# A change to a kernel

A Trainium2 kernel in raw Bass. Each change is traced through the code before it is run; then its result is given, and at the end why.

## The inputs

The reference program's inputs, by name, type and shape:

~~~text
x: float32 [4, 1024, 256]
ctx_1024: float32 [4, 64, 256]
itok_BxS_8_8191: int32 [4, 1024]
itok_BxS2_1_8191: int32 [4, 64]
mask_BxSxS2_if1: int32 [4, 1024, 64]
mask_Bx1xSxS2_bf0: bool [4, 1, 1024, 64]
L0_attn_Wq: float32 [256, 64]
L0_attn_Wk: float32 [256, 64]
L0_attn_Wv: float32 [256, 64]
L0_attn_Wo: float32 [64, 256]
L0_attn_bo: float32 [256]
L0_attn_Wg: float32 [256, 1]
L0_attn_bg: float32 [1]
L0_attn_decay_param: float32 [1]
L0_xattn_W_q: float32 [256, 256]
L0_xattn_W_k: float32 [256, 256]
L0_xattn_W_v: float32 [256, 256]
L0_xattn_W_o: float32 [256, 256]
L0_ffn_w12: float32 [8, 512, 256]
L0_ffn_w3: float32 [8, 256, 256]
L0_ffn_shared_w1: float32 [1024, 256]
L0_ffn_shared_w2: float32 [1024, 256]
L0_ffn_shared_w3: float32 [256, 1024]
L0_ffn_router_w: float32 [8, 256]
L0_ffn_expert_bias: float32 [8]
L1_attn_global_token: float32 [1, 1, 256]
L1_attn_qkv_w: float32 [768, 256]
L1_attn_proj_w: float32 [256, 256]
L1_attn_proj_b: float32 [256]
L1_xattn_Wq: float32 [256, 256]
L1_xattn_bq: float32 [256]
L1_xattn_Wk: float32 [256, 256]
L1_xattn_bk: float32 [256]
L1_xattn_Wv: float32 [256, 256]
L1_xattn_bv: float32 [256]
L1_xattn_Wo: float32 [256, 256]
L1_xattn_bo: float32 [256]
L1_ffn_w1: float32 [1024, 256]
L1_ffn_b1: float32 [1024]
L1_ffn_w2: float32 [256, 1024]
L1_ffn_b2: float32 [256]
~~~

## The kernel

This version passes the check below. Parts that the changes do not touch are left out, as marked.

~~~python
from contextlib import ExitStack
import concourse.bass as bass
from concourse import mybir
P = 128
F32 = mybir.dt.float32
F32R = mybir.dt.float32r
BF16 = mybir.dt.bfloat16
F16 = mybir.dt.float16
FP8 = mybir.dt.float8e4
I32 = mybir.dt.int32
ALU = mybir.AluOpType
ACT = mybir.ActivationFunctionType
AX = mybir.AxisListType
B, S, D = 4, 1024, 256
T = B * S
G = 512
NG = T // G
SUB = G // P
KC = D // P
M = 64
CH = S // P
NH, HD = 16, 16
S2 = 64
HID = 256
NE = 8
NS = 4
NB = NS + NE
H1 = 1024
EPS = 1e-5
NEG = -1e30
N1 = S + 1
KT = CH + 1
class Pools:
# ... lines 34 to 42 left out
    def settle(self, eng):
        eng.sem_inc(self.settled, 1)
# ... lines 45 to 47 left out
    def sb(self, name, shape, dt=F32):
        return self.ctx.enter_context(self.nc.sbuf_tensor(f"{self.prefix}_{name}", shape, dt))
    def psum(self, name, shape, dt=F32):
        return self.ctx.enter_context(self.nc.psum_tensor(f"{self.prefix}_{name}", shape, dt))
    def sem(self, name, from_one=True):
        self.sems.append(self.nc.alloc_semaphore(f"{self.prefix}_{name}"))
# ... lines 54 to 56 left out
    def pair(self, name, from_one=True):
        return [self.sem(f"{name}{p}", from_one) for p in range(2)]
# ... lines 59 to 131 left out
        at = pl.sb("at", [P, B, P])
# ... lines 133 to 162 left out
        def _(sp):
            sp.dma_start(wqk[:], w_qk).then_inc(consts, 16)
            sp.dma_start(wkvg[:], w_kvg).then_inc(consts, 16)
            sp.dma_start(wo[:], w_o).then_inc(consts, 16)
            sp.dma_start(bg[:], b_g).then_inc(consts, 16)
            sp.dma_start(dpar[:], decay_param).then_inc(consts, 16)
            sp.dma_start(idn[:], ident).then_inc(consts, 16)
            def turn(c, j, p):
                sp.wait_ge(x_used, 1 + c + 1)
                for k in range(KC):
                    sp.dma_start(xt[:, p, k], xT_v[:, k, :, bass.ds(c * P, P)]).then_inc(loaded[p], 16)
                sp.dma_start(xr[:, p], x_v[bass.ds(c * P, P)]).then_inc(loaded[p], 16)
            in_pairs(sp, CH, turn)
        @block.gpsimd
        def _(pool):
            norm.gpsimd_start(pool)
            in_pairs(pool, CH, lambda c, j, p: norm.gpsimd(pool, c))
        @block.scalar
        def _(act):
            act.wait_ge(consts, 97)
            act.activation(dsig[:], dpar[:], ACT.Sigmoid).then_inc(sig_done, 1)
            def turn(c, j, p):
                act.wait_ge(projected, 1 + c * 4 + 1)
                act.wait_ge(a_ready, 1 + c)
                act.activation(qT[:], ps_q[0:M, :], ACT.Copy).then_inc(q_copied, 1)
                act.wait_ge(projected, 1 + c * 4 + 2)
                act.activation(kT[:], ps_k[0:M, :], ACT.Copy).then_inc(k_copied, 1)
                act.wait_ge(projected, 1 + c * 4 + 4)
                act.activation(gate[:], ps_g, ACT.Sigmoid, bias=bg[:, 0:1]).then_inc(gate_done, 1)
                act.wait_ge(o_ready, 1 + c + 1)
                act.wait_ge(y_ready, 1 + c)
                act.activation(oT[0:M, :], ps_o[0:M, :], ACT.Copy).then_inc(o_copied, 1)
                act.wait_ge(out_done, 1 + c + 1)
                act.dma_start(out_v[bass.ds(c * P, P)], yout[:, p]).then_inc(stored[p], 16)
            in_pairs(act, CH, turn)
            for p in range(2):
                act.wait_ge(stored[p], 1 + 16 * (CH // 2) + 16)
        @block.vector
        def _(dve):
            dve.sem_inc(x_used, 2)
            for p in range(2):
                dve.sem_inc(stored[p], 16)
            dve.memset(ones[:], 1.0).then_inc(ones_set, 1)
            dve.memset(dpow[:], 0.0).then_inc(ones_set, 1)
            dve.memset(state[:], 0.0).then_inc(state_set, 1)
            dve.memset(oT[M:M + 1, :], 1.0).then_inc(state_set, 1)
            dve.wait_ge(sig_done, 2)
            dve.tensor_scalar(dec[:], dsig[:], 0.999 - 0.9, 0.9, ALU.mult, ALU.add).then_inc(dec_done, 1)
            dve.wait_ge(dec_done, 2)
            dve.wait_ge(ones_set, 3)
            dve.tensor_scalar(dfull[:], ones[:], dec[:, 0:1], None, ALU.mult).then_inc(dfull_done, 1)
            dve.wait_ge(dfull_done, 2)
            dve.tensor_tensor_scan(tri[:], dfull[:], idn[:], 0.0, ALU.mult, ALU.add).then_inc(table_done, 1)
            dve.tensor_tensor_scan(dpow[:], dfull[0:M, :], dpow[:], 1.0, ALU.mult, ALU.add).then_inc(table_done, 1)
            dve.wait_ge(table_done, 3)
            dve.wait_ge(state_set, 3)
            def turn(c, j, p):
                dve.wait_ge(q_copied, 1 + c + 1)
                dve.wait_ge(o_ready, 1 + c)
                dve.tensor_tensor(qdT[:].rearrange("m (b t) -> m b t", b=B), qT[:].rearrange("m (b t) -> m b t", b=B),
                                  dpow[:, None, :].to_broadcast([M, B, P]), ALU.mult).then_inc(qd_copied, 1)
                dve.wait_ge(projected, 1 + c * 4 + 3)
                dve.wait_ge(s_ready, 1 + c)
                dve.tensor_scalar(kd[:], ps_kv[:, :, 0:M], tri[:, P - 1:P], None, ALU.mult).then_inc(kd_done, 1)
                dve.wait_ge(gate_done, 1 + c + 1)
                dve.tensor_tensor(gate2[:], gate[:], gate[:], ALU.mult).then_inc(gate2_done, 1)
                dve.wait_ge(gate2_done, 1 + c + 1)
                dve.tensor_tensor(gv[:], ps_kv[:, :, M:2 * M], gate2[:].to_broadcast([P, B, M]),
                                  ALU.mult).then_inc(gv_done, 1)
                dve.wait_ge(a_ready, 1 + c + 1)
                dve.tensor_tensor(at[:], ps_a[:], tri[:, None, :].to_broadcast([P, B, P]), ALU.mult).then_inc(a_masked, 1)
                dve.wait_ge(s_ready, 1 + c + 1)
                dve.wait_ge(o_ready, 1 + c + 1)
                dve.scalar_tensor_tensor(state[:], state[:], dpow[:, P - 1:P], ps_s, ALU.mult, ALU.add).then_inc(s_updated, 1)
                for h in range(2):
                    dve.wait_ge(y_ready, 1 + c + 1)
                    dve.tensor_tensor(rows[:, 2 * h:2 * h + 2], xr[:, p, 2 * h:2 * h + 2], ps_y[:, 2 * h:2 * h + 2],
                                      ALU.add).then_inc(added, 1)
                dve.wait_ge(added, 1 + c * 2 + 2)
                dve.sem_inc(x_used, 1)
                norm.vector_stats(dve, c, rows)
                dve.wait_ge(stored[p], 1 + j * 16 + 16)
                norm.vector_scale(dve, c, yout[:, p], rows).then_inc(out_done, 1)
            in_pairs(dve, CH, turn)
# ... lines 247 to 389 left out
            def turn(g, j, p, before, end):
                if first:
                    if before == 2:
                        sp.wait_ge(added, 1 + g * 2 - 2)
                        pl.settle(sp)
                    sp.dma_start(xb[:, p], x_v[:, bass.ds(g * SUB, SUB)]).then_inc(x_again[p], 16)
                if before == 2:
                    store(g - 2, p)
                if type(g) is not int or g + 2 < NG:
                    if first:
                        sp.wait_ge(x_turned, 1 + g * 2 + 2)
                        pl.settle(sp)
                        sp.wait_ge(pos_done, 1 + g + 1)
                        pl.settle(sp)
                    else:
                        sp.wait_ge(xb_done, 1 + g + 1)
                        pl.settle(sp)
                    sp.wait_ge(pen_done, 1 + g + 1)
                    pl.settle(sp)
                    load(g + 2, p)
# ... lines 410 to 415 left out
        def _(pool):
            norm.gpsimd_start(pool)
            pool.wait_ge(consts, 1 + n_consts)
            def penalty(g, j, p):
                pool.wait_ge(loaded[p], 1 + j * n_loads + n_loads)
                pl.settle(pool)
                if first:
                    pool.tensor_scalar(pen[:, p], mk[:, p], 0.0, -3e38, ALU.is_equal, ALU.mult).then_inc(pen_half, 1)
                    pool.wait_ge(pen_half, 1 + g + 1)
                    pl.settle(pool)
                    pool.tensor_scalar(pen[:, p], pen[:, p], 1e3, 1.0, ALU.mult, ALU.mult).then_inc(pen_done, 1)
                else:
                    pool.tensor_scalar(pen[:, p], mk[:, p], -3e38, 1e3, ALU.mult, ALU.mult).then_inc(pen_done, 1)
            def divide(t, s):
                pool.wait_ge(den_done, 1 + t + 1)
                pool.tensor_tensor(e[:, s], e[:, s], rden[:, s].to_broadcast([P, NH, S2]), ALU.mult).then_inc(divided, 1)
            penalty(0, 0, 0)
            def turn(g, j, p, before, end):
                for s in range(SUB):
                    t = g * SUB + s
                    pool.wait_ge(topped, 1 + t + 1)
                    pool.tensor_tensor(e[:, s], e[:, s], top[:, s].to_broadcast([P, NH, S2]),
                                       ALU.subtract).then_inc(shifted, 1)
                    if s or before:
                        divide(t - 1, (s - 1) % SUB)
                    if s == 1 and before == 2:
                        norm.gpsimd(pool, g - 2)
                    if s == 1 and not first:
                        if before == 2:
                            pool.wait_ge(added, 1 + g * 2 - 2)
                        pool.tensor_tensor(xb[:, p], xr[:, p], bo[:, None, :].to_broadcast([P, SUB, D]), ALU.add).then_inc(xb_done, 1)
                if before:
                    pool.wait_ge(masked, 1 + g * SUB)
                if not end:
                    penalty(g + 1, j + p, 1 - p)
            peeled_pairs(pool, NG, turn)
            divide(NG * SUB - 1, SUB - 1)
            for g in (NG - 2, NG - 1):
                norm.gpsimd(pool, g)
# ... lines 455 to 486 left out
            def turn(g, j, p, before, end):
                for s in range(SUB):
                    act.wait_ge(shifted, 1 + g * SUB + (s + 1))
                    act.activation(e[:, s], e[:, s], ACT.Exp).then_inc(exped, 1)
                    if s >= 2:
                        copy_turned(g, s - 2, p, before)
                    elif before:
                        copy_turned(g - 1, s + 2, 1 - p)
                    if s == 1 and not end:
                        copy_rows(g + 1)
                    if s == 2 and not end:
                        if first:
                            copy_positions(g + 1, j + p, 1 - p)
                        copy_queries(g + 1, 1 - p)
                    if s == 3 and before:
                        copy_outputs(g - 1)
# ... lines 503 to 560 left out
            def turn(g, j, p, before, end):
                dve.wait_ge(pen_done, 1 + g + 1)
                for s in range(SUB):
                    t = g * SUB + s
                    dve.wait_ge(s_ready, 1 + t + 1)
                    if before:
                        dve.wait_ge(e_turned, 1 + t * 2 - 6)
                    dve.tensor_tensor(e[:, s], ps_s[s % 2][:].rearrange("p c (h k) -> p (c h) k", k=S2),
                                      pen[:, p, None, s, :].to_broadcast([P, NH, S2]), ALU.add).then_inc(masked, 1)
                    dve.wait_ge(masked, 1 + t + 1)
                    dve.tensor_reduce(top[:, s], e[:, s], axis=AX.X, op=ALU.max).then_inc(topped, 1)
                    if s or before:
                        finish(t - 1, (s - 1) % SUB)
                    if s == 0 and before == 2:
                        add_rows(g - 2, j - 1, p)
                    if s == 1 and p == 1:
                        if before == 2:
                            dve.wait_ge(o_ready, 1 + g * 2 - 2)
                        dve.tensor_copy(vnow[:], vblk[:, bass.ds(j, 1)][:, 0] if type(j) is not int else vblk[:, j]).then_inc(v_now, 1)
                    if s == 2 and before == 2:
                        scale_rows(g - 2, j - 1, p)
# ... lines 582 to 656 left out
            def turn(g, j, p, before, end):
                for s in range(SUB):
                    if s < SUB - 1:
                        scores(g, j, s + 1, p, before)
                    elif not end:
                        scores(g + 1, j + p, 0, 1 - p, 1)
                    if s >= 2:
                        turn_e(g, s - 2, before)
                    elif before:
                        turn_e(g - 1, s + 2)
                    if s == 0 and before == 2:
                        project(g - 2)
                    if s == 1 and not end:
                        if before == 2:
                            pe.wait_ge(added, 1 + g * 2 - 2)
                        turn_rows(g + 1, j + p, 1 - p)
                    if s == 2 and not end:
                        queries(g + 1)
                    if s == 3 and before:
                        if not end:
                            pe.wait_ge(q_copied, 1 + g * 2 + 4)
                        products(g - 1, j - 1 + p, 1 - p)
# ... lines 679 to 685 left out
def routed_feed_forward(nc, x, x_out, w_up, w_down, w_router, b_expert, before, ident):
    with ExitStack() as ctx:
# ... lines 688 to 709 left out
        NW = KC * 2 * HID + KC * D
# ... lines 711 to 723 left out
        NU = NB * KC
        NY = 1 + NE
        n_consts = 16 * 4
        w_in = pl.pair("w_in")
        SPLIT = ((0, 0), (0, 1), (1, 0))
# ... lines 729 to 737 left out
        def _(sp):
            for dst, src in ((idn, ident), (wr, w_router), (lower, before)):
                sp.dma_start(dst[:], src).then_inc(consts, 16)
            sp.dma_start(be[:], b_expert.to_broadcast([P, NE])).then_inc(consts, 16)
            def load(g, p):
                sp.dma_start(xr[:, p], x_v[:, bass.ds(g * SUB, SUB)]).then_inc(loaded[p], 16)
            def store(g, p):
                sp.wait_ge(out_done, 1 + g + 1)
                pl.settle(sp)
                sp.dma_start(out_v[:, bass.ds(g * SUB, SUB)], yout[:, p]).then_inc(stored[p], 16)
            for p in range(2):
                load(p, p)
            for i in range(NB):
                if i >= 2:
                    sp.wait_ge(w_split, 1 + i - 1)
                sp.dma_start(up_in[i % 2], w_up[:, i]).then_inc(w_in[i % 2], 16)
                sp.dma_start(down_in[i % 2], w_down[:, i]).then_inc(w_in[i % 2], 16)
            def turn(g, j, p, before, end):
                if before:
                    store(g - 1, 1 - p)
                if type(g) is not int or g + 2 < NG:
                    sp.wait_ge(x_used, 1 + g + 1)
                    pl.settle(sp)
                    load(g + 2, p)
            peeled_pairs(sp, NG, turn)
            store(NG - 1, 1)
            for p in range(2):
                sp.wait_ge(stored[p], 1 + 16 * (NG // 2))
        @block.gpsimd
        def _(pool):
            norm.gpsimd_start(pool)
            in_pairs(pool, NG, lambda g, j, p: norm.gpsimd(pool, g))
        @block.scalar
        def _(act):
            def high_of_weights(i):
                act.wait_ge(w_in[i % 2], 1 + (i // 2 + 1) * 32)
                act.activation(w12[0][:, i], up_in[i % 2], ACT.Copy).then_inc(w_high, 1)
                act.activation(w3[0][:, i], down_in[i % 2], ACT.Copy).then_inc(w_high, 1)
            def round_hidden(g, u):
                act.wait_ge(h_done, 1 + g * NU + (u + 1))
                act.wait_ge(h_used, 1 + g * NU + max(0, u - 2))
                act.activation(hS[0][:, u % 3], hT[:, u % 2], ACT.Copy).then_inc(high_done, 1)
            def copy_rows(g):
                if type(g) is not int or g:
                    act.wait_ge(h_ready, 1 + g * NU)
                    act.wait_ge(x_split, 1 + g * KC)
                for k in range(KC):
                    act.wait_ge(x_turned, 1 + g * KC + (k + 1))
                    act.activation(xT[:, k], ps_h[0][:, k], ACT.Copy).then_inc(x_copied, 1)
                    act.activation(xS[0][:, k], ps_h[0][:, k], ACT.Copy).then_inc(x_copied, 1)
            def turn(g, j, p, before, end):
                act.wait_ge(gates_done, 1 + g)
                act.wait_ge(r_ready, 1 + g + 1)
                act.activation(score[:], ps_h[1][:, 0, 0:SUB * NE].rearrange("p (t e) -> p t e", e=NE),
                               ACT.Sigmoid).then_inc(scored, 1)
                for u in range(NU):
                    act.wait_ge(h_ready, 1 + g * NU + (u + 1))
                    act.wait_ge(h_done, 1 + (g * NU + (u - 1) if u else g * NU))
                    act.activation(silu[:, u % 2], ps_h[u % 2][:, 0], ACT.Silu).then_inc(silu_done, 1)
                    if u:
                        round_hidden(g, u - 1)
                    if not before and u % KC == 0 and u // KC + 2 < NB:
                        high_of_weights(u // KC + 2)
                round_hidden(g, NU - 1)
                if not end:
                    copy_rows(g + 1)
            high_of_weights(0)
            copy_rows(0)
            high_of_weights(1)
            peeled_pairs(act, NG, turn)
# ... lines 808 to 870 left out
            def turn(g, j, p, before, end):
                for u in range(NU):
                    dve.wait_ge(silu_done, 1 + g * NU + (u + 1))
                    dve.wait_ge(low_done, 1 + g * NU + max(0, u - 1))
                    dve.tensor_tensor(hT[:, u % 2], silu[:, u % 2], ps_h[u % 2][:, 1], ALU.mult).then_inc(h_done, 1)
                    if u:
                        rest_of(g, u - 1)
                    if u == 1 and before:
                        last_sums(g - 1, 1 - p)
                    if u == 3 and before:
                        scale(g - 1, j - 1 + p, 1 - p)
                    if u == 5:
                        choose(g)
                    if not before and u % KC == 0 and u // KC + 2 < NB:
                        low_of_weights(u // KC + 2)
                    if u >= 3 and sum_of(u - 3)[2]:
                        add(g, p, sum_of(u - 3)[0])
                rest_of(g, NU - 1)
                if not end:
                    rest_of_rows(g + 1)
# ... lines 891 to 951 left out
def quantized_feed_forward(nc, x, x_out, w_up, b_up, w_down, b_down, ident):
    with ExitStack() as ctx:
        pl = Pools(nc, ctx, "fq")
        NU = H1 // P
# ... lines 956 to 971 left out
        NB_H = 4
# ... lines 973 to 980 left out
        SPLIT = ((0, 0), (0, 1), (1, 0))
# ... lines 982 to 986 left out
        def _(sp):
            for dst, src in ((idn, ident), (w1, w_up), (w2, w_down), (b1, b_up)):
                sp.dma_start(dst[:], src).then_inc(consts, 16)
            sp.dma_start(b2[:], b_down.to_broadcast([P, D])).then_inc(consts, 16)
            def load(g, p):
                sp.dma_start(xr[:, p], x_v[:, bass.ds(g * SUB, SUB)]).then_inc(loaded[p], 16)
            for p in range(2):
                load(p, p)
            def turn(g, j, p, before, end):
                if type(g) is not int or g + 2 < NG:
                    sp.wait_ge(x_used, 1 + g + 1)
                    pl.settle(sp)
                    load(g + 2, p)
                sp.wait_ge(out_done, 1 + g + 1)
                pl.settle(sp)
                sp.dma_start(out_v[:, bass.ds(g * SUB, SUB)], yout[:, p]).then_inc(stored[p], 16)
            peeled_pairs(sp, NG, turn)
            for p in range(2):
                sp.wait_ge(stored[p], 1 + 16 * (NG // 2))
        @block.gpsimd
        def _(pool):
            norm.gpsimd_start(pool)
            in_pairs(pool, NG, lambda g, j, p: norm.gpsimd(pool, g))
        @block.scalar
        def _(act):
            act.wait_ge(consts, 1 + n_consts)
            act.activation(w1S[0][:], w1[:], ACT.Copy).then_inc(w1_high, 1)
            def copy_rows(g):
                for k in range(KC):
                    act.wait_ge(x_turned, 1 + g * KC + (k + 1))
                    act.activation(xS[0][:, k], ps_x[:, k], ACT.Copy).then_inc(x_copied, 1)
            copy_rows(0)
            def turn(g, j, p, before, end):
                if before == 2:
                    act.wait_ge(y_ready, 1 + g * 2 - 2)
                for u in range(NU):
                    act.wait_ge(h_ready, 1 + g * NU + (u + 1))
                    pl.settle(act)
                    act.activation(hq[:, p, u], ps_h[:, u % NB_H], ACT.Relu, bias=b1[:, u:u + 1], saturate=False).then_inc(h_done, 1)
                if not end:
                    copy_rows(g + 1)
            peeled_pairs(act, NG, turn)
        @block.vector
        def _(dve):
            dve.wait_ge(consts, 1 + n_consts)
            dve.tensor_copy(w2q[:], w2[:], saturate=False).then_inc(w2_done, 1)
            dve.tensor_copy(b2q[:], b2[:]).then_inc(b2_done, 1)
            dve.wait_ge(b2_done, 2)
            dve.wait_ge(w1_high, 2)
            dve.tensor_tensor(w1S[1][:], w1[:], w1S[0][:].bitcast(F32), ALU.subtract).then_inc(w1_split, 1)
            def rest_of_rows(g):
                for k in range(KC):
                    dve.wait_ge(x_copied, 1 + g * KC + (k + 1))
                    dve.tensor_tensor(xS[1][:, k], ps_x[:, k], xS[0][:, k].bitcast(F32), ALU.subtract).then_inc(x_split, 1)
            rest_of_rows(0)
            def turn(g, j, p, before, end):
                if not end:
                    rest_of_rows(g + 1)
                for h in range(2):
                    dve.wait_ge(y_ready, 1 + g * 2 + (h + 1))
                    dve.tensor_tensor(zq[:, 2 * h:2 * h + 2], ps_y[:, 2 * h:2 * h + 2], b2q[:, None, :].to_broadcast([P, 2, D]),
                                      ALU.add).then_inc(z_done, 1)
                dve.wait_ge(z_done, 1 + g * 2 + 2)
                dve.wait_ge(out_done, 1 + g)
                dve.tensor_tensor(rows[:], xr[:, p], zq[:], ALU.add).then_inc(added, 1)
                dve.wait_ge(added, 1 + g + 1)
                dve.sem_inc(x_used, 1)
                norm.vector_stats(dve, g, rows)
                dve.wait_ge(stored[p], 1 + j * 16)
                norm.vector_scale(dve, g, yout[:, p], rows).then_inc(out_done, 1)
            peeled_pairs(dve, NG, turn)
        @block.tensor
        def _(pe):
            pe.wait_ge(consts, 1 + n_consts)
            pe.wait_ge(w2_done, 2)
            def turn_rows(g, j, p):
                pe.wait_ge(loaded[p], 1 + j * 16 + 16)
                for k in range(KC):
                    for t in range(SUB):
                        last = pe.transpose(ps_x[:, k, t * P:(t + 1) * P], xr[:, p, t, k * P:(k + 1) * P], idn[:])
                    last.then_inc(x_turned, 1)
            turn_rows(0, 0, 0)
            pe.wait_ge(w1_split, 2)
            def turn(g, j, p, before, end):
                pe.wait_ge(x_split, 1 + g * KC + KC)
                for u in range(NU):
                    pe.wait_ge(h_done, 1 + g * NU + max(0, u + 1 - NB_H))
                    for k in range(KC):
                        for n, (a, b) in enumerate(SPLIT):
                            last = pe.matmul(ps_h[:, u % NB_H], w1S[a][:, k, u * P:(u + 1) * P], xS[b][:, k],
                                             start=k == 0 and n == 0, stop=k == KC - 1 and n == 2)
                    last.then_inc(h_ready, 1)
                if not end:
                    turn_rows(g + 1, j + p, 1 - p)
                pe.wait_ge(h_done, 1 + g * NU + NU)
                pe.wait_ge(z_done, 1 + g * 2)
                pl.settle(pe)
                for h in range(2):
                    for t in (2 * h, 2 * h + 1):
                        for u in range(NU):
                            last = pe.matmul(ps_y[:, t], hq[:, p, u, t * P:(t + 1) * P], w2q[:, u], start=u == 0, stop=u == NU - 1)
                    last.then_inc(y_ready, 1)
            peeled_pairs(pe, NG, turn)
def self_attention_inputs(nc, x, global_token, w_q, w_k, w_v, q_parts, k_parts, v, ident):
    with ExitStack() as ctx:
# ... lines 1092 to 1114 left out
        NC = 2 * KC
# ... lines 1116 to 1123 left out
        def _(sp):
            for dst, src in ((idn, ident), (wq, w_q), (wk, w_k), (wv, w_v), (gt, global_token)):
                sp.dma_start(dst[:], src).then_inc(consts, 16)
            def load(g, p):
                sp.dma_start(xr[:, p], x_v[:, bass.ds(g * SUB, SUB)]).then_inc(loaded[p], 16)
            for p in range(2):
                load(p, p)
            def turn(g, j, p, before, end):
                if type(g) is not int or g + 2 < NG:
                    sp.wait_ge(x_turned, 1 + g * KC + KC)
                    pl.settle(sp)
                    load(g + 2, p)
                for done, n in ((high_done, NC), (middle_done, NC), (low_done, NC), (v_copied, 2)):
                    sp.wait_ge(done, 1 + g * n + n)
                    pl.settle(sp)
                for z in range(3):
                    sp.dma_start(q_v[z][:, :, bass.ds(g * G, G)], parts[:, p, z, 0:KC]).then_inc(stored[p], 16)
                    sp.dma_start(k_v[z, j][:, :, 1 + p * G:1 + (p + 1) * G], parts[:, p, z, KC:NC]).then_inc(stored[p], 16)
                sp.dma_start(v_v[j][:, p * SUB:(p + 1) * SUB], vs[:, p]).then_inc(stored[p], 16)
            peeled_pairs(sp, NG, turn)
            for p in range(2):
                sp.wait_ge(stored[p], 1 + n_stores * (NG // 2))
        @block.gpsimd
        def _(pool):
            pool.wait_ge(g_rest, 2)
            pool.tensor_copy(kg[:, 1], kg_rest[:]).then_inc(g_middle, 1)
            pool.wait_ge(g_middle, 2)
            pool.wait_ge(g_low, 2)
            pool.wait_ge(vg_copied, 2)
            for b in range(B):
                for z in range(3):
                    pool.dma_start(k_v[z, b][:, :, 0:1], kg[:, z, :, None], allow_slow_non_contiguous=True).then_inc(g_stored, 16)
                pool.dma_start(v[b, 0:1], vg[:]).then_inc(g_stored, 16)
            def turn(g, j, p):
                for c in range(NC):
                    pool.wait_ge(rest_done, 1 + g * NC + (c + 1))
                    pl.settle(pool)
                    pool.tensor_copy(parts[:, p, 1, c], rest[:, c]).then_inc(middle_done, 1)
            in_pairs(pool, NG, turn)
            pool.wait_ge(g_stored, 4 * B * 16)
        @block.scalar
        def _(act):
            act.wait_ge(kg_ready, 2)
            act.activation(kg[:, 0], ps_x[:, 0, 0:KC], ACT.Copy).then_inc(g_high, 1)
            act.wait_ge(vg_ready, 2)
            act.activation(vg[:], ps_v[0:1, 0], ACT.Copy).then_inc(vg_copied, 1)
            def copy_rows(g, p):
                if type(g) is not int or g >= 2:
                    act.wait_ge(v_ready, 1 + g * 2 - 2)
                for k in range(KC):
                    act.wait_ge(x_turned, 1 + g * KC + (k + 1))
                    act.activation(xT[:, p, k], ps_x[:, k], ACT.Copy).then_inc(x_copied, 1)
            copy_rows(0, 0)
            def turn(g, j, p, before, end):
                if before == 2:
                    act.wait_ge(stored[p], 1 + j * n_stores)
                for c in range(NC):
                    act.wait_ge(qk_ready, 1 + g * NC + (c + 1))
                    act.activation(parts[:, p, 0, c], ps_qk[:, c], ACT.Copy).then_inc(high_done, 1)
                if not end:
                    copy_rows(g + 1, 1 - p)
            peeled_pairs(act, NG, turn)
        @block.vector
        def _(dve):
            dve.wait_ge(g_high, 2)
            dve.tensor_tensor(kg_rest[:], ps_x[:, 0, 0:KC], kg[:, 0], ALU.subtract).then_inc(g_rest, 1)
            dve.wait_ge(g_middle, 2)
            dve.tensor_tensor(kg[:, 2], kg_rest[:], kg[:, 1], ALU.subtract).then_inc(g_low, 1)
            def turn(g, j, p):
                dve.wait_ge(stored[p], 1 + j * n_stores)
                dve.wait_ge(low_done, 1 + g * NC)
                for c in range(NC):
                    dve.wait_ge(high_done, 1 + g * NC + (c + 1))
                    dve.tensor_tensor(rest[:, c], ps_qk[:, c], parts[:, p, 0, c], ALU.subtract).then_inc(rest_done, 1)
                for h in range(2):
                    dve.wait_ge(v_ready, 1 + g * 2 + (h + 1))
                    dve.tensor_copy(vs[:, p, 2 * h:2 * h + 2], ps_v[:, 2 * h:2 * h + 2]).then_inc(v_copied, 1)
                for c in range(NC):
                    dve.wait_ge(middle_done, 1 + g * NC + (c + 1))
                    dve.tensor_tensor(parts[:, p, 2, c], rest[:, c], parts[:, p, 1, c], ALU.subtract).then_inc(low_done, 1)
            in_pairs(dve, NG, turn)
        @block.tensor
        def _(pe):
            pe.wait_ge(consts, 1 + n_consts)
            for c in range(KC):
                for k in range(KC):
                    last = pe.matmul(ps_x[:, 0, c:c + 1], wk[:, k, c * P:(c + 1) * P], gt[:, k:k + 1], start=k == 0, stop=k == KC - 1)
            last.then_inc(kg_ready, 1)
            for k in range(KC):
                last = pe.matmul(ps_v[0:1, 0], gt[:, k:k + 1], wv[:, k], start=k == 0, stop=k == KC - 1)
            last.then_inc(vg_ready, 1)
            pe.wait_ge(g_rest, 2)
            pe.wait_ge(vg_copied, 2)
            def turn_rows(g, j, p):
                pe.wait_ge(loaded[p], 1 + j * 16 + 16)
                pe.wait_ge(x_copied, 1 + g * KC)
                for k in range(KC):
                    for t in range(SUB):
                        last = pe.transpose(ps_x[:, k, t * P:(t + 1) * P], xr[:, p, t, k * P:(k + 1) * P], idn[:])
                    last.then_inc(x_turned, 1)
            turn_rows(0, 0, 0)
            def turn(g, j, p, before, end):
                pe.wait_ge(x_copied, 1 + g * KC + KC)
                for c in range(NC):
                    w = (wq, wk)[c // KC]
                    pe.wait_ge(rest_done, 1 + g * NC)
                    for k in range(KC):
                        last = pe.matmul(ps_qk[:, c], w[:, k, (c % KC) * P:(c % KC + 1) * P], xT[:, p, k], start=k == 0, stop=k == KC - 1)
                    last.then_inc(qk_ready, 1)
                if not end:
                    turn_rows(g + 1, j + p, 1 - p)
                for h in range(2):
                    pe.wait_ge(v_copied, 1 + g * 2)
                    for t in (2 * h, 2 * h + 1):
                        for k in range(KC):
                            last = pe.matmul(ps_v[:, t], xT[:, p, k, t * P:(t + 1) * P], wv[:, k], start=k == 0, stop=k == KC - 1)
                    last.then_inc(v_ready, 1)
            peeled_pairs(pe, NG, turn)
def self_attention(nc, q_parts, k_parts, v, oT, sums, penalty_q, penalty_k, late_half, late_pen, ident):
    with ExitStack() as ctx:
        pl = Pools(nc, ctx, "sa")
        R = 4
        NT = B * NH // R
        q_rows, k_rows = (0, 0, 1, 1, 0, 2), (0, 1, 0, 1, 2, 0)
        KR = len(q_rows) * HD
        idn = pl.sb("ident", [P, P])
        penq = pl.sb("penq", [P, P], BF16)
        penk = pl.sb("penk", [P, P], BF16)
        lateh = pl.sb("lateh", [P, P], BF16)
        latep = pl.sb("latep", [P, 64], BF16)
        cf = pl.sb("cf", [P, 4, P])
        qs = pl.sb("qs", [KR + 1, R, R, S], BF16)
        ks = pl.sb("ks", [KR + 1, R, R, N1 + 3], BF16)
        vin = pl.sb("vin", [P, R, KT, R, HD])
        v4 = pl.sb("v4", [P, R, KT, R, 32])
        mx = pl.sb("mx", [P, R, CH, 3])
        neg = pl.sb("neg", [P, R * CH])
        negT = pl.sb("negT", [R * CH, 2, P], BF16)
        pT = pl.sb("pT", [P, 2, R, 512])
        o4 = pl.sb("o4", [P, 2, 2, 512])
        NB_M, NB_X = 3, 3
        ps_m = pl.psum("ps_m", [P, NB_M, 512])
        ps_x = pl.psum("ps_x", [P, NB_X, 512])
        ps_o = pl.psum("ps_o", [P, 2, 512])
        SPREAD, NEG_AFTER = 0.9, 1
        m_units = [(g, i, n, lo, min(lo + 512, (P * i + 192) if i < CH - 1 else N1))
                   for i in range(CH) for n, lo in enumerate(range(0, (P * i + 192) if i < CH - 1 else N1, 512)) for g in range(R)]
        NM = len(m_units)
        steps = []
        for h in (1, 0):
            for c in range(KT):
                lo, hi = max(0, c * P - 1, h * 512), (h + 1) * 512
                if lo < hi:
                    steps.append((h, c, lo, hi))
        NX = len(steps)
        first_of = {h: min(k for k, u in enumerate(steps) if u[0] == h) for h in range(2)}
        last_of = {h: max(k for k, u in enumerate(steps) if u[0] == h) for h in range(2)}
        pieces = []
        for k, (h, c, lo, hi) in enumerate(steps):
            w = steps[k - 1][3] - steps[k - 1][2] if k else 0
            cut = w // 2 if w > 128 and k - 1 not in first_of.values() else 0
            pieces += [("scores", k, 0, hi - lo), ("scores", k, 1, hi - lo)] + ([("values", k - 1, (0, cut), 4 * cut)] if cut else [])
            pieces += [("scores", k, 2, hi - lo), ("scores", k, 3, hi - lo)] + ([("values", k - 1, (cut, w), 4 * (w - cut))] if w else [])
        work = [piece[3] + 120 for piece in pieces]
        m_until = [min(NM, round(NM * sum(work[:i + 1]) / (sum(work) * SPREAD))) for i in range(len(work))]
        turn_neg_at = min(i for i, m in enumerate(m_until) if m == NM) + NEG_AFTER
        consts, consts_done, zeroed, shift_ones = (pl.sem(n) for n in ("consts", "consts_done", "zeroed", "shift_ones"))
        loaded = [pl.sem(f"loaded{i}") for i in range(R)]
        neg_back, stored = pl.pair("neg_back"), pl.pair("stored")
        names = ("v_done", "m_ready", "m_done", "neg_done", "neg_turned", "x_ready", "exped", "pv_done", "o_copied")
        v_done, m_ready, m_done, neg_done, neg_turned, x_ready, exped, pv_done, o_copied = (pl.sem(n) for n in names)
        n_loads = 16 * (2 * len(q_rows) + 2)
        n_stores = 16 * 2 * R
        pl.start()
        block = ctx.enter_context(nc.Block())
        q_v = q_parts.rearrange("z (s g e) (b t) -> z s b e g t", g=R, e=HD, b=B)
        k_v = k_parts.rearrange("z b (s g e) n -> z b s e g n", g=R, e=HD)
        v_v = v[:, 0:S].rearrange("b (c p) (s f) -> b s p c f", p=P, f=R * HD)
        v_l = v[:, S:N1].rearrange("b o (s f) -> b s o f", f=R * HD)
        oT_v = oT.rearrange("(s g e) (b t) -> s b g e t", g=R, e=HD, b=B)
        sums_v = sums.rearrange("(s g) (b t) -> s b g t", g=R, b=B)
        def turns(eng, body):
            with eng.Fori(0, B - 1) as b:
                for s in range(R):
                    body(b * R + s, b, s, False)
            for s in range(R):
                body((B - 1) * R + s, B - 1, s, True)
        def loads(sp, b, s, start=False):
            for j, (zq, zk) in enumerate(zip(q_rows, k_rows)):
                sp.dma_start(qs[HD * j:HD * (j + 1), s], q_v[zq, s, b]).then_inc(loaded[s], 16)
                sp.dma_start(ks[HD * j:HD * (j + 1), s, :, 0:N1], k_v[zk, b, s]).then_inc(loaded[s], 16)
            if start:
                sp.wait_ge(zeroed, 1 + 1)
            sp.dma_start(vin[:, s, 0:CH].rearrange("p c r e -> p c (r e)"), v_v[b, s]).then_inc(loaded[s], 16)
            sp.dma_start(vin[0:1, s, CH].rearrange("p r e -> p (r e)"), v_l[b, s]).then_inc(loaded[s], 16)
        def neg_back_in(sp, n_copied, s, k):
            sp.wait_ge(m_done, 1 + n_copied * (NM + 1))
            sp.dma_start(qs[KR:KR + 1, s].rearrange("o g (i t) -> o (g i) t", t=P), negT[:, s % 2]).then_inc(neg_back[s % 2], 16)
        @block.sync
        def _(sp):
            for i, src in enumerate((penalty_q, penalty_k, late_half, late_pen)):
                sp.dma_start(cf[:, i, 0:src.shape[1]], src).then_inc(consts, 16)
            for s in range(R):
                loads(sp, 0, s, start=True)
                if s == 0:
                    sp.dma_start(idn[:], ident).then_inc(consts, 16)
            neg_back_in(sp, 1, 0, 0)
            def turn(n, b, s, tail):
                if not (tail and s == R - 1):
                    neg_back_in(sp, n + 2, (s + 1) % R, b)
                sp.wait_ge(o_copied, 1 + n * 2 + 2)
                for g in range(R):
                    sp.dma_start(oT_v[s, b, g], o4[32 * g:32 * g + HD, s % 2].rearrange("p h t -> p (h t)")).then_inc(stored[s % 2], 16)
                    sp.dma_start(sums_v[s, b, g:g + 1], o4[32 * g + HD:32 * g + HD + 1, s % 2].rearrange("p h t -> p (h t)")).then_inc(stored[s % 2], 16)
                if not tail:
                    sp.wait_ge(pv_done, 1 + n * NX + NX)
                    loads(sp, b + 1, s)
            turns(sp, turn)
            for p in range(2):
                sp.wait_ge(stored[p], 1 + n_stores * (NT // 2) + n_stores)
        @block.gpsimd
        def _(pool):
            pool.memset(vin[:], 0.0).then_inc(zeroed, 1)
            pool.memset(v4[:], 0.0).then_inc(zeroed, 1)
            pool.wait_ge(zeroed, 3)
            pool.memset(v4[:, :, :, :, HD:HD + 1], 1.0).then_inc(zeroed, 1)
            pool.wait_ge(zeroed, 4)
            def turn(n, b, s, tail):
                pool.wait_ge(loaded[s], 1 + b * n_loads + n_loads)
                pl.settle(pool)
                pool.tensor_copy(v4[:, s, :, :, 0:HD], vin[:, s]).then_inc(v_done, 1)
            turns(pool, turn)
        @block.scalar
        def _(act):
            def copy_out(n, b, s, h):
                act.wait_ge(pv_done, 1 + n * NX + (last_of[h] + 1))
                act.wait_ge(stored[s % 2], 1 + (b * 2 + s // 2) * n_stores + n_stores)
                act.activation(o4[:, s % 2, h], ps_o[:, h], ACT.Copy).then_inc(o_copied, 1)
            def turn(n, b, s, tail):
                for k, (h, c, lo, hi) in enumerate(steps):
                    act.wait_ge(pv_done, 1 + n * NX + max(0, k - 1))
                    rows, w = (P, hi - lo) if c < CH else (1, 1)
                    for g in range(R):
                        act.wait_ge(x_ready, 1 + n * (R * NX) + (R * k + g + 1))
                        act.activation(pT[0:rows, k % 2, g, 0:w], ps_x[0:rows, (R * k + g) % NB_X, 0:w], ACT.Exp,
                                       scale=0.25).then_inc(exped, 1)
                    if k == last_of[1] + 1:
                        copy_out(n, b, s, 1)
                copy_out(n, b, s, 0)
            for p in range(2):
                act.sem_inc(stored[p], n_stores)
            turns(act, turn)
        @block.vector
        def _(dve):
            dve.memset(ks[KR:KR + 1], 1.0).then_inc(shift_ones, 1)
            dve.wait_ge(consts, 1 + 16 * 5)
            for i, dst in enumerate((penq, penk, lateh, latep)):
                last = dve.tensor_copy(dst[:], cf[:, i, 0:dst.shape[1]])
            last.then_inc(consts_done, 1)
            dve.memset(mx[:], 3.0 * NEG).then_inc(consts_done, 1)
            dve.wait_ge(consts_done, 3)
            def maxima(n, s, reused):
                for i, (g, t, blk, lo, hi) in enumerate(m_units):
                    dve.wait_ge(m_ready, 1 + n * NM + (i + 1))
                    dve.tensor_reduce(mx[:, g, t, blk:blk + 1], ps_m[:, i % NB_M, 0:hi - lo], axis=AX.X, op=ALU.max).then_inc(m_done, 1)
                dve.wait_ge(m_done, 1 + n * (NM + 1) + NM)
                dve.wait_ge(neg_turned, 1 + n)
                dve.tensor_reduce(neg[:], mx[:].rearrange("p g t k -> p (g t) k"), axis=AX.X, op=ALU.max, negate=True).then_inc(neg_done, 1)
                dve.wait_ge(neg_turned, 1 + n + 1)
                dve.wait_ge(neg_back[s % 2], 1 + reused * 16)
                dve.tensor_copy(negT[:, s % 2], ps_m[0:R * CH, 0, 0:P]).then_inc(m_done, 1)
            maxima(0, 0, 0)
            def turn(n, b, s, tail):
                if not (tail and s == R - 1):
                    maxima(n + 1, (s + 1) % R, b * 2 + (s + 1) // 2)
            turns(dve, turn)
        @block.tensor
        def _(pe):
            def maximum(n, s, i):
                g, t, blk, lo, hi = m_units[i]
                pe.wait_ge(m_done, 1 + n * (NM + 1) + max(0, i + 1 - NB_M))
                a, z = max(lo, P * t + 64), min(hi, P * t + 192)
                last = pe.matmul(ps_m[:, i % NB_M, 0:hi - lo], qs[0:KR, s, g, t * P:(t + 1) * P], ks[0:KR, s, g, lo:hi],
                                 start=True, stop=True)
                if a < z:
                    last = pe.matmul(ps_m[:, i % NB_M, a - lo:z - lo], penq[0:2, :], penk[0:2, a - P * t - 64:z - P * t - 64],
                                     start=False, stop=True, skip_group_check=True)
                last.then_inc(m_ready, 1)
            def turn_neg(n):
                pe.wait_ge(neg_done, 1 + n + 1)
                pe.transpose(ps_m[0:R * CH, 0, 0:P], neg[:], idn[:]).then_inc(neg_turned, 1)
            def scores(n, s, k, g):
                h, c, lo, hi = steps[k]
                i = R * k + g
                to = ps_x[:, i % NB_X]
                pe.wait_ge(exped, 1 + n * (R * NX) + max(0, i + 1 - NB_X))
                if c == CH:
                    last = pe.matmul(to[0:1, 0:1], ks[:, s, g, S:N1], qs[:, s, g, S - 1:S], start=True, stop=True)
                else:
                    a, z = max(lo, P * c - 1), min(hi, P * c + 63)
                    last = pe.matmul(to[:, 0:hi - lo], ks[:, s, g, c * P:(c + 1) * P], qs[:, s, g, lo:hi], start=True, stop=True)
                    if a < z:
                        last = pe.matmul(to[:, a - lo:z - lo], lateh[0:1, :], latep[0:1, 0:z - a],
                                         start=False, stop=True, skip_group_check=True)
                last.then_inc(x_ready, 1)
            def values(n, s, k, part):
                h, c, lo, hi = steps[k]
                rows, w = (P, hi - lo) if c < CH else (1, 1)
                a, z = part
                if a == 0:
                    pe.wait_ge(exped, 1 + n * (R * NX) + R * (k + 1))
                    if k == 0:
                        pe.wait_ge(o_copied, 1 + n * 2)
                    pl.settle(pe)
                for g in range(R):
                    last = pe.matmul(ps_o[32 * g:32 * g + 32, h, 512 - w + a:512 - w + z], v4[0:rows, s, c, g],
                                     pT[0:rows, k % 2, g, a:z], start=k == first_of[h], stop=k == last_of[h],
                                     skip_group_check=True)
                if z == w:
                    last.then_inc(pv_done, 1)
            pe.wait_ge(consts_done, 3)
            pe.wait_ge(loaded[0], 1 + n_loads)
            for i in range(NM):
                maximum(0, 0, i)
            turn_neg(0)
            pe.wait_ge(shift_ones, 2)
            def turn(n, b, s, tail):
                ahead = not (tail and s == R - 1)
                pe.wait_ge(neg_back[s % 2], 1 + (b * 2 + s // 2) * 16 + 16)
                pe.wait_ge(v_done, 1 + n + 1)
                if ahead:
                    nxt = (s + 1) % R
                    pe.wait_ge(loaded[nxt], 1 + (b + (s + 1) // R) * n_loads + n_loads)
                done = 0
                for i, (what, k, part, _) in enumerate(pieces):
                    if what == "scores":
                        scores(n, s, k, part)
                    else:
                        values(n, s, k, part)
                    if ahead:
                        for m in range(done, m_until[i]):
                            maximum(n + 1, nxt, m)
                        done = m_until[i]
                        if i == turn_neg_at:
                            turn_neg(n + 1)
                values(n, s, NX - 1, (0, 1))
            turns(pe, turn)
def self_attention_output(nc, x, x_out, oT, sums, w_o, b_o, spread, ident):
    with ExitStack() as ctx:
        pl = Pools(nc, ctx, "so")
        idn = pl.sb("ident", [P, P])
        wo = pl.sb("wo", [P, KC, D])
        bo = pl.sb("bo", [P, D])
        spr = pl.sb("spr", [NH, KC, P])
        xr = pl.sb("xr", [P, 2, SUB, D])
        ot = pl.sb("ot", [P, 2, KC, G])
        sm = pl.sb("sm", [NH, 2, G])
        rs = pl.sb("rs", [P, SUB, NH])
        rsT = pl.sb("rsT", [NH, G])
        on = pl.sb("on", [P, 2, KC, G])
        xb = pl.sb("xb", [P, 2, SUB, D])
        rows = pl.sb("rows", [P, SUB, D])
        yout = pl.sb("yout", [P, 2, SUB, D])
        norm = Norm(pl)
        ps_s = pl.psum("ps_s", [P, 512])[:, 0:SUB * NH].rearrange("p (t h) -> p t h", h=NH)
        ps_r = pl.psum("ps_r", [P, G])
        ps_b = pl.psum("ps_b", [P, KC, G])
        ps_y = pl.psum("ps_y", [P, SUB, D])
        consts, loaded, stored = pl.sem("consts"), pl.pair("loaded"), pl.pair("stored")
        names = ("s_turned", "inverted", "r_turned", "r_copied", "spread_done", "divided", "y_ready",
                 "xb_done", "added", "out_done")
        (s_turned, inverted, r_turned, r_copied, spread_done, divided, y_ready, xb_done, added,
         out_done) = (pl.sem(n) for n in names)
        n_consts = 16 * 4
        pl.start()
        block = ctx.enter_context(nc.Block())
        x_v = x.rearrange("(t p) d -> p t d", p=P)
        out_v = x_out.rearrange("(t p) d -> p t d", p=P)
        oT_v = oT.rearrange("(c p) n -> p c n", p=P)
        @block.sync
        def _(sp):
            for dst, src in ((idn, ident), (wo, w_o), (spr, spread)):
                sp.dma_start(dst[:], src).then_inc(consts, 16)
            sp.dma_start(bo[:], b_o.to_broadcast([P, D])).then_inc(consts, 16)
            def load(g, p):
                sp.dma_start(sm[:, p], sums[:, bass.ds(g * G, G)]).then_inc(loaded[p], 16)
                sp.dma_start(ot[:, p], oT_v[:, :, bass.ds(g * G, G)]).then_inc(loaded[p], 16)
                sp.dma_start(xr[:, p], x_v[:, bass.ds(g * SUB, SUB)]).then_inc(loaded[p], 16)
            for p in range(2):
                load(p, p)
            def turn(g, j, p, before, end):
                if type(g) is not int or g + 2 < NG:
                    sp.wait_ge(divided, 1 + g * KC + KC)
                    pl.settle(sp)
                    sp.wait_ge(xb_done, 1 + g + 1)
                    pl.settle(sp)
                    load(g + 2, p)
                sp.wait_ge(out_done, 1 + g + 1)
                pl.settle(sp)
                sp.dma_start(out_v[:, bass.ds(g * SUB, SUB)], yout[:, p]).then_inc(stored[p], 16)
            peeled_pairs(sp, NG, turn)
            for p in range(2):
                sp.wait_ge(stored[p], 1 + 16 * (NG // 2))
        @block.gpsimd
        def _(pool):
            norm.gpsimd_start(pool)
            pool.wait_ge(consts, 1 + n_consts)
            def with_bias(g, j, p):
                pool.wait_ge(loaded[p], 1 + j * 48 + 48)
                pool.tensor_tensor(xb[:, p], xr[:, p], bo[:, None, :].to_broadcast([P, SUB, D]), ALU.add).then_inc(xb_done, 1)
            with_bias(0, 0, 0)
            def turn(g, j, p, before, end):
                if not end:
                    if before:
                        pool.wait_ge(added, 1 + g * 2)
                    with_bias(g + 1, j + p, 1 - p)
                norm.gpsimd(pool, g)
            peeled_pairs(pool, NG, turn)
        @block.scalar
        def _(act):
            def copy_inverses(g):
                act.wait_ge(r_turned, 1 + g + 1)
                if type(g) is not int or g:
                    act.wait_ge(spread_done, 1 + g * KC)
                act.activation(rsT[:], ps_r[0:NH, :], ACT.Copy).then_inc(r_copied, 1)
            copy_inverses(0)
            def turn(g, j, p, before, end):
                if not end:
                    copy_inverses(g + 1)
            peeled_pairs(act, NG, turn)
        @block.vector
        def _(dve):
            def invert(g):
                dve.wait_ge(s_turned, 1 + g + 1)
                if type(g) is not int or g:
                    dve.wait_ge(r_turned, 1 + g)
                dve.reciprocal(rs[:], ps_s[:]).then_inc(inverted, 1)
            def divide(g, p):
                if type(g) is not int or g >= 2:
                    dve.wait_ge(y_ready, 1 + g * 2 - 2)
                for c in range(KC):
                    dve.wait_ge(spread_done, 1 + g * KC + (c + 1))
                    dve.tensor_tensor(on[:, p, c], ot[:, p, c], ps_b[:, c], ALU.mult).then_inc(divided, 1)
            invert(0)
            divide(0, 0)
            def turn(g, j, p, before, end):
                if not end:
                    invert(g + 1)
                dve.wait_ge(xb_done, 1 + g + 1)
                dve.wait_ge(out_done, 1 + g)
                for h in range(2):
                    dve.wait_ge(y_ready, 1 + g * 2 + (h + 1))
                    dve.tensor_tensor(rows[:, 2 * h:2 * h + 2], xb[:, p, 2 * h:2 * h + 2], ps_y[:, 2 * h:2 * h + 2],
                                      ALU.add).then_inc(added, 1)
                if not end:
                    divide(g + 1, 1 - p)
                dve.wait_ge(added, 1 + g * 2 + 2)
                norm.vector_stats(dve, g, rows)
                dve.wait_ge(stored[p], 1 + j * 16)
                norm.vector_scale(dve, g, yout[:, p], rows).then_inc(out_done, 1)
            peeled_pairs(dve, NG, turn)
        @block.tensor
        def _(pe):
            pe.wait_ge(consts, 1 + n_consts)
            def turn_sums(g, j, p):
                pe.wait_ge(loaded[p], 1 + j * 48 + 48)
                pl.settle(pe)
                for t in range(SUB):
                    last = pe.transpose(ps_s[:, t], sm[:, p, t * P:(t + 1) * P], idn[0:NH, 0:NH])
                last.then_inc(s_turned, 1)
            def turn_inverses(g):
                pe.wait_ge(inverted, 1 + g + 1)
                for t in range(SUB):
                    last = pe.transpose(ps_r[0:NH, t * P:(t + 1) * P], rs[:, t], idn[:])
                last.then_inc(r_turned, 1)
            def spread_inverses(g):
                pe.wait_ge(r_copied, 1 + g + 1)
                if type(g) is not int or g:
                    pe.wait_ge(divided, 1 + g * KC)
                for c in range(KC):
                    pe.matmul(ps_b[:, c], spr[:, c], rsT[:], start=True, stop=True).then_inc(spread_done, 1)
            def project(g, p, h):
                if type(g) is not int or g:
                    pe.wait_ge(added, 1 + g * 2)
                for t in (2 * h, 2 * h + 1):
                    for c in range(KC):
                        last = pe.matmul(ps_y[:, t], on[:, p, c, t * P:(t + 1) * P], wo[:, c], start=c == 0, stop=c == KC - 1)
                last.then_inc(y_ready, 1)
            turn_sums(0, 0, 0)
            turn_inverses(0)
            spread_inverses(0)
            def turn(g, j, p, before, end):
                if not end:
                    turn_sums(g + 1, j + p, 1 - p)
                pe.wait_ge(divided, 1 + g * KC + KC)
                project(g, p, 0)
                if not end:
                    turn_inverses(g + 1)
                project(g, p, 1)
                if not end:
                    spread_inverses(g + 1)
            peeled_pairs(pe, NG, turn)
def program(nc, a, out):
    def rows(name):
        return nc.dram_tensor(name, [T, D], F32).ap()
    x1, x2, x3, x4, x5 = (rows(f"rows{i}") for i in range(1, 6))
    q_parts = nc.dram_tensor("queries", [3, D, T], BF16).ap()
    k_parts = nc.dram_tensor("keys", [3, B, D, N1], BF16).ap()
    v = nc.dram_tensor("values", [B, N1, D], F32).ap()
    oT = nc.dram_tensor("attended", [D, T], F32).ap()
    sums = nc.dram_tensor("sums", [NH, T], F32).ap()
# ... lines 1635 to 1648 left out
    def chunked(w):
        return np.ascontiguousarray(w.reshape(-1, P, w.shape[-1]).transpose(1, 0, 2))
    def columns(v):
        return np.ascontiguousarray(v.reshape(-1, P).T)
# ... lines 1653 to 1688 left out
    before = np.arange(NE)[None, :] < np.arange(NE)[:, None]
# ... lines 1690 to 1708 left out
def kernel(**inputs):
# ... lines 1710 to 1714 left out
    args = {k[3:]: nc.dram_tensor(k, v.shape, mybir.dt.from_np(v.dtype), kind="ExternalInput").ap() for k, v in arrays.items()}
    out = nc.dram_tensor("out_rows", [T, D], F32, kind="ExternalOutput").ap()
# ... lines 1717 to 1720 left out
~~~

## The check

Each version is built for the chip and then run in the instruction-level simulator with its race detector on. The run must end, and the outputs must be finite and agree with the reference within bounds. A version can fail by a data race, a semaphore race, a deadlock, NaN or inf, wrong values, a read of memory that it has not written, or a refusal by the build. The simulator fills memory that was never written with NaN and refuses most reads of bytes that still belong to an earlier tile.

## Change 1, to the kernel above

~~~diff
--- before.py
+++ after.py
@@ -1348,6 +1348,8 @@
             pool.wait_ge(zeroed, 3)
             pool.memset(v4[:, :, :, :, HD:HD + 1], 1.0).then_inc(zeroed, 1)
             pool.wait_ge(zeroed, 4)
+            pool.memset(ks[KR:KR + 1], 1.0).then_inc(shift_ones, 1)
+            pool.wait_ge(shift_ones, 2)
             def turn(n, b, s, tail):
                 pool.wait_ge(loaded[s], 1 + b * n_loads + n_loads)
                 pl.settle(pool)
@@ -1375,7 +1377,6 @@
             turns(act, turn)
         @block.vector
         def _(dve):
-            dve.memset(ks[KR:KR + 1], 1.0).then_inc(shift_ones, 1)
             dve.wait_ge(consts, 1 + 16 * 5)
             for i, dst in enumerate((penq, penk, lateh, latep)):
                 last = dve.tensor_copy(dst[:], cf[:, i, 0:dst.shape[1]])
~~~

### Trace

1. Hunk one, gpsimd block of `self_attention`: after `pool.wait_ge(zeroed, 4)` it adds `pool.memset(ks[KR:KR + 1], 1.0).then_inc(shift_ones, 1)` and `pool.wait_ge(shift_ones, 2)`. Hunk two, vector block: the same memset with its increment is removed. Touched: SBUF `ks` partition KR, semaphore `shift_ones`, and the Pool and DVE queues.

2. Numbers. `q_rows` has 6 entries and HD = 16, so KR = 96. `ks` is [97, 4, 4, N1 + 3] in BF16, with N1 = 1025, so a row holds 1028 elements. The memset covers partition 96 only, 16 × 1028 = 16448 elements. Start partition 96 is a quadrant start, and one partition is used. The operand lies in SBUF, so the rule that GpSimd cannot touch PSUM is not met. The Trainium skill's GPSIMD page lists `memset` among that engine's common operations. Pool already issues memsets of fp32 tiles here; the bf16 dtype at value 1.0 is exact.

3. Who else writes `ks`? `loads` writes `ks[HD * j:HD * (j + 1), s, :, 0:N1]` for j = 0..5, partitions 0 to 95. Partition 96 is never a DMA target in `ks`; `neg_back_in` writes `qs[KR:KR + 1, s]`, a different tensor. So no write overlaps the memset.

4. Who reads partition 96 of `ks`? `maximum` uses `ks[0:KR, ...]`, partitions 0 to 95. `scores` uses `ks[:, s, g, c * P:(c + 1) * P]` and `ks[:, s, g, S:N1]`, all 97. The first `scores` comes after `pe.wait_ge(shift_ones, 2)`, which precedes `turns(pe, turn)`. The largest column is c = 7, up to 1024, and then column 1024; both are inside the memset.

5. Semaphore base. Waits use 1 + count, since `sem(..., from_one=True)` and `pl.start()` give a start of one; the body of `start` is left out. `shift_ones` begins at 1 and the single increment takes it to 2. The former incrementer was DVE, now Pool; the count stays one. Could a semaphore be tied to an engine by `start`? `shift_ones` is created by name only, in `pl.sem(n) for n in ("consts", "consts_done", "zeroed", "shift_ones")`, and `zeroed` in the same list is incremented by Pool. No engine is given.

6. Does a second waiter matter? Pool and PE both wait for value 2, nothing clears it within printed code, and only one increment exists. Each wait can be met only by that increment.

7. Did the DVE side rely on the removed memset? Next on DVE is `dve.wait_ge(consts, 1 + 16 * 5)`; then copies, then `mx` memset, then `dve.wait_ge(consts_done, 3)`. The removed line had no DVE wait and DVE reads no `ks`. The increments of `consts_done` are unchanged: 1 + 1 + 1 = 3.

8. Is there a cycle? PE first waits for `consts_done` 3 and `loaded[0]`, runs all `maximum(0, 0, i)` and `turn_neg(0)`, then waits for `shift_ones`. Pool reaches its new memset after `zeroed` goes 1 → 2 → 3 → 4, all by its own memsets, with no input from PE or DVE. SP needs `zeroed` at 2 in `loads(..., start=True)`: met by the first Pool memset of `vin`. So Pool depends on nobody, and its memset must complete.

9. That SP wait is `sp.wait_ge(zeroed, 1 + 1)` while Pool's first two memsets both increment. Pool cores are not a barrier between instructions, as the skill's GPSIMD page warns, but these increments and the two memsets are unaltered by the diff, and nothing was added before or between them. The new line comes after value 4. The question is closed for the change.

10. Neighbours on Pool: the preceding memset writes `v4`, closed by `pool.wait_ge(zeroed, 4)`. The following work is `pool.wait_ge(loaded[s], ...)` and the `v4` copy, disjoint from `ks`. The new wait holds back only `v_done`, first needed by PE at `pe.wait_ge(v_done, 1 + n + 1)` in turn 0. It delays and cannot block.

11. Previous use of the SBUF bytes: `ks` is allocated in the stage's own `ExitStack`, and an earlier stage may have used those addresses. Was DVE's order against the former stage needed? The memset runs inside `nc.Block()`, opened after `pl.start()`. The Pool `vin` and `v4` memsets, and SP's loads into `ks`, stand at the same entry unguarded, so the separation must come from before the block, as from `start`, whose body is left out. The new memset additionally comes later than those Pool writes.

12. Shared port: DVE and GpSimd can block each other, which costs time and changes no value. Duration of 16448 elements on one partition is finite and not a fault.

13. Weighing: no fault was found. The riskiest new access is the Pool write of `ks[96]` against PE's read in `scores`; it is closed by `pe.wait_ge(shift_ones, 2)` with one completion increment attached to the memset. The forecast is a pass, with residual doubt only over the unseen `start`.

Verdict before the run: it passes the check (chance of passing: 95 in 100).

### Result

The version passed the check.

## Why change 1 passed

A near version failed with a data race:

~~~text
RaceCondition: Serialization hazard (Pool instruction with Q7 core 0 writing SBUF partitions 96-111 then Pool instruction with Q7 core 6 writing SBUF partitions 96-111): the earlier instruction is Pool instruction #192 and engine Pool is only synchronized with Pool instructions through #191 when the current instruction issues; two Q7 cores both reading, or both writing, the same 16 SBUF partitions at the same time can corrupt data and hang the Pool engine (seen on trn2 hardware). Make the Pool engine wait for the earlier instruction's completion before it issues the current one.
Earlier instruction:
[cut]
~~~

From that version to this one:

~~~diff
--- before.py
+++ after.py
@@ -1350,4 +1350,5 @@
             pool.wait_ge(zeroed, 4)
             pool.memset(ks[KR:KR + 1], 1.0).then_inc(shift_ones, 1)
+            pool.wait_ge(shift_ones, 2)
             def turn(n, b, s, tail):
                 pool.wait_ge(loaded[s], 1 + b * n_loads + n_loads)
~~~

The weak place is the pair of Pool writes around the moved memset. `pool.memset(ks[KR:KR + 1], 1.0)` starts at partition 96, and in a Pool compute instruction the Q7 cores are counted from the operand's start, so core 0 writes there. The next Pool compute instruction, `pool.tensor_copy(v4[:, s, :, :, 0:HD], vin[:, s])`, starts at partition 0, so core 6 writes 96-111. The bytes are disjoint, but the checker forbids two cores writing the same 16 partitions at once.

`pool.wait_ge(shift_ones, 2)` closes it. `shift_ones` starts at 1 and its one increment hangs on the memset, so 2 means the memset has completed. The near version lacks only that line. Its message names core 0 then core 6 on partitions 96-111, with Pool synchronized only through #191 and the earlier instruction #192. That is likely this memset and copy; the cut message does not print them. The wait on `loaded[s]` follows DMAs and does not wait for the memset.

On the other side, the full-height `v4` memset before it is closed by `pool.wait_ge(zeroed, 4)`. In the first kernel the memset ran on DVE, so no Q7 core touched `ks`.

The deciding rule comes from the message. The GPSIMD page of the Trainium skill adds that consecutive Pool instructions are no barrier between cores.

On a chip. No chip run of this version is shown, and a pass in the simulator leaves that open.

The trace in hindsight. The forecast was right. Its reasons missed the real risk: no step asks which Q7 core serves partition 96. Step 4 and step 8 soundly settle the PE read and the absence of a cycle.

Step 10 is right that the wait cannot block, but it is false in "The new wait holds back only `v_done`" as the wait's whole effect, and "disjoint from `ks`" does not close the pair: the wait orders core 0's write before core 6's write on partitions 96-111.

Step 13 is false in "The riskiest new access is the Pool write of `ks[96]` against PE's read": the near version kept `pe.wait_ge(shift_ones, 2)` and still failed.

The counts 16448, 2, 3 and 4 recount correctly. Steps 5 and 11 rested on the left-out `start`; the run settles those doubts for the simulator only.

To carry over. When a compute instruction whose operand starts at a partition other than 0 moves to Pool, count the Q7 cores from that start and check for a completion wait between it and each neighbouring Pool instruction that reaches the same 16 partitions, even where the bytes are disjoint.
